# A change to a kernel

A Trainium2 kernel in raw Bass. Each change is traced through the code before it is run; then its result is given, and at the end why.

## The inputs

From the reference program:

~~~python
kernel_name = 'mk_gnn_preln_d2_gnn_r8_2dc41a'
~~~

The reference program's inputs, by name, type and shape:

~~~text
x: float32 [12500, 128]
src: int32 [400000]
dst: int32 [400000]
edge_attr_42: float32 [400000, 42]
edge_weight: float32 [400000]
node_vec: float32 [12500]
L0_gnn_w_rel1: float32 [10, 128, 128]
L0_gnn_root1: float32 [128, 128]
L0_gnn_b1: float32 [128]
L0_gnn_w_rel2: float32 [10, 128, 128]
L0_gnn_root2: float32 [128, 128]
L0_gnn_b2: float32 [128]
L1_gnn_W_l: float32 [128, 128]
L1_gnn_W_r: float32 [128, 128]
L1_gnn_att: float32 [4, 32]
L1_gnn_bias: float32 [128]
~~~

## The kernel

This version passes the check below. Parts that the changes do not touch are left out, as marked.

~~~python
from contextlib import ExitStack
import concourse.bass as bass
from concourse import mybir
F32 = mybir.dt.float32
BF16 = mybir.dt.bfloat16
I32 = mybir.dt.int32
ALU = mybir.AluOpType
ACT = mybir.ActivationFunctionType
AX = mybir.AxisListType.X
ds = bass.ds
P = 128
N = 12500
D = 128
E = 400000
NREL, ATTR, EMB = 10, 42, 16
H, C = 4, 32
SLOPE, EPS = 0.2, 1e-5
NT = -(-N // P)
LAST = N - (NT - 1) * P
TILES = E // P
G = 5
GROUPS = TILES // G
GE = G * P
# ... lines 24 to 30 left out
CH = 125
CT = TILES // CH
# ... lines 33 to 37 left out
W = D + H
TOP = max((NT - 1) * W, (SLOTS - 1) * G * W, TILES, NT * P)
WN = 12
KW = WN * NREL
WT = 10
TN = WN * WT
QT = -(-N // TN)
NW = QT * WT
UN = 10
QSTEPS = -(-(GROUPS + NW - 1) // UN) * UN
# ... lines 48 to 61 left out
PTOP = (QSLOTS - 1) * G * W * QPACK + GROUPS
XROWS = N - (QT - 1) * TN
LROWS = NT * P - (QT - 1) * TN
NB = QT // BT
LOCALS = 16
LATE = 5
BLOCK = 25
ROWS = BLOCK * G
NBLK = -(-(GROUPS + NT - 1) // BLOCK)
GW = G * W
HEADT = 3
LOW = 1.0e38
KEY = 1048576.0
# ... lines 75 to 81 stand in the diff
assert UN * READ_AT >= GROUPS - 1 + ALOOK and UN == ALOOK and QROUNDS == READ_AT + QT - 1 and QT == NB * BT
# ... lines 83 to 88 stand in the diff
    outer = ExitStack()
    spent = []
    def sem(name, brief=False):
        one = nc.alloc_semaphore(name)
        if brief:
            spent.append(one)
        return one
# ... lines 96 to 99 left out
    def sbuf(stack, name, shape, dt=F32):
        return stack.enter_context(nc.sbuf_tensor(name, shape, dt))
# ... lines 102 to 140 left out
    with outer:
        A_all = sbuf(outer, "A", [P, max(NT * W, QT * D)])
        A = A_all[:, 0:NT * W]
        local = sbuf(outer, "local", [P, LOCALS * 46 * G])
# ... lines 145 to 147 left out
        cols = sbuf(outer, "cols", [P, P])
# ... lines 149 to 159 left out
        class Relations:
# ... lines 161 to 173 left out
            def part(self, dve, n, h, step):
# ... lines 175 to 193 left out
                if step == 4:
                    v.tensor_scalar(self.rel[:, h * EB:(h + 1) * EB], self.top[:, :], -1.0, float(NREL), ALU.mult,
                                    ALU.add).then_inc(self.s_op, 1)
# ... lines 197 to 201 left out
            def key(self, dve, n, c):
                gate(dve, "dve", (self.s_turned, n + 1))
                nc.vector.scalar_tensor_tensor(key_f[:, ds(c * CH, CH)], dst_f[:, ds(c * CH, CH)], float(NREL), self.pk[:, 0:CH],
                                               ALU.mult, ALU.add).then_inc(self.s_key, 1)
        def prologue():
            with ExitStack() as st:
# ... lines 208 to 239 left out
                early = [range(q, min(q + 4, CT)) for q in range(0, CT, 4)]
# ... lines 241 to 246 left out
                s_x = [sem(f"t1_x_in{k}", True) for k in range(3)]
# ... lines 248 to 250 left out
                with nc.Block() as block:
# ... lines 252 to 261 left out
                    def tables_in(sp):
# ... lines 263 to 266 left out
                        sp.dma_start(base[:, :], base_dram.rearrange("(a s) -> a s", a=1).to_broadcast([P, PLANE])).then_inc(s_step, 16)
                        sp.dma_start(qbase[:, :], qbase_dram.rearrange("(a s) -> a s", a=1).to_broadcast([P, QPLANE])).then_inc(s_step, 16)
# ... lines 269 to 291 left out
                    def _(pool):
                        nc.gpsimd.iota(cols[:, :], [[1, P]], base=0, channel_multiplier=0, allow_small_or_imprecise_dtypes=True).then_inc(s_iota, 1)
                        nc.gpsimd.iota(rowid[:, :], [[0, 1]], base=0, channel_multiplier=1, allow_small_or_imprecise_dtypes=True).then_inc(s_iota, 1)
                        nc.gpsimd.iota(falling[:, :], [[-1, NREL]], base=NREL, channel_multiplier=0, allow_small_or_imprecise_dtypes=True).then_inc(s_iota, 1)
                        nc.gpsimd.iota(gnum, [[1, GROUPS]], base=0, channel_multiplier=0, allow_small_or_imprecise_dtypes=True).then_inc(s_iota, 1)
# ... lines 297 to 301 left out
                    def _(dve):
# ... lines 303 to 309 left out
                        def stats(b):
                            k = b % 2
                            dve.wait_ge(s_x[b % 3], 16 * (b // 3 + 1) + (16 if b == NB - 1 else 0))
# ... lines 313 to 405 left out
                    def _(act):
                        a = nc.scalar
                        xv = x[0:(QT - 1) * TN, :].rearrange("(i p) d -> p i d", p=TN)
                        def load_x(b):
# ... lines 410 to 414 left out
                            act.dma_start(xt[:, 0:n, :], xv[:, b * BT:b * BT + n, :]).then_inc(s_x[k], 16)
                            if n < BT:
                                act.dma_start(xin[k][0:XROWS, n * D:], x[(QT - 1) * TN:N, :]).then_inc(s_x[k], 16)
                        def deviation(b):
# ... lines 419 to 422 left out
                            a.activation(rs[k][:, 0, :], mv[k][:, :, 1], ACT.Sqrt, bias=eps[0:TN, 0:1]).then_inc(s_std, 1)
                        def rows(b):
# ... lines 425 to 428 left out
                            for q in range(BT):
                                last = a.activation(hb[k][:, q * W:q * W + D], xin[b % 3][:, q * D:(q + 1) * D], ACT.Relu,
                                                    scale=rs[k][:, 1, q:q + 1], bias=rs[k][:, 2, q:q + 1])
                            last.then_inc(s_hn, 1)
# ... lines 433 to 449 left out
                    def _(pe):
                        t = nc.tensor
                        def turn_early(of, base_n):
                            for n, q in enumerate(early):
                                if base_n + n >= 2:
                                    pe.wait_ge(s_pa, base_n + n - 1)
                                for j, c in enumerate(q):
                                    last = t.transpose(pz[(base_n + n) % 2][:, j * CH:(j + 1) * CH], of[:, c * P:(c + 1) * P], ident[0:CH, 0:CH])
                                last.then_inc(s_tz, 1)
                        def spread(n, of):
# ... lines 460 to 463 left out
                            t.matmul(psf[:, 512:GROUPS], ones[0:1, :], of[0:1, 512:GROUPS], start=True, stop=True).then_inc(s_psf, 1)
# ... lines 465 to 474 left out
                        pe.wait_ge(s_pa, 2 * len(early))
# ... lines 476 to 503 left out
        def rgcn_pass(name, first, following):
            with ExitStack() as st:
# ... lines 506 to 509 left out
                S = [sbuf(st, f"{name}_s{k}", [TN, NREL * W1]) for k in range(2)]
# ... lines 511 to 538 left out
                with nc.Block() as block:
# ... lines 540 to 637 left out
                    def _(dve):
# ... lines 639 to 645 left out
                        def mean(j, c, k):
# ... lines 647 to 664 left out
                            if here and k == 4:
# ... lines 666 to 669 left out
                                else:
                                    v.tensor_tensor(to, to, po, ALU.add).then_inc(s_add, 1)
# ... lines 672 to 677 left out
                        def body(j, c, chunk, early, steps_on=True):
# ... lines 679 to 682 left out
                            if early and not first:
                                columns = load(dve, DVE_, attcol, LOCALS * i, LOCALS, TILES - G)
                                for m in range(LOCALS):
                                    to = v.tensor_tensor(local[:, ds(G * LOCALS * i + G * m, G)], dst_f[:, ds(columns[m], G)],
                                                         base[:, ds(LOCALS * i + m, 1)].to_broadcast([P, G]), ALU.subtract)
                                to.then_inc(s_local, 1)
                            for k in range(UN):
                                if steps_on:
# ... lines 691 to 696 left out
                                    v.scalar_tensor_tensor(acc[k][:, :], acc[(k - 1) % ALOOK][:, :], cont[0:KW, ds(s, 1)], pg[bank(c, k)],
                                                           ALU.mult, ALU.add).then_inc(s_acc, 1)
# ... lines 699 to 705 left out
                        v.tensor_copy(colsp, cols[:, 0:KW]).then_inc(s_set, 1)
# ... lines 707 to 718 left out
                    def _(pe):
                        t = nc.tensor
                        def turn(odd, which, to):
                            for m, r in enumerate(which):
                                of = S[odd][:, r * W1:r * W1 + D] if r < NREL else own[odd]
                                last = t.transpose(to[:, m * TN:(m + 1) * TN], of, ident[0:TN, 0:TN])
                            last.then_inc(s_t, 1)
                        def mean(j, c, k):
# ... lines 727 to 737 left out
                            if here and k == 2:
# ... lines 739 to 741 left out
                                for r in range(parts):
                                    last = t.matmul(po, St[:, r * TN:(r + 1) * TN], wrel[:, r * D:(r + 1) * D], start=(r == 0), stop=(r == NREL - 1 and not first))
                                if first:
                                    last = t.matmul(po, then.ones[0:1, 0:TN], brow, start=False, stop=True)
                                last.then_inc(s_m, 1)
                        def body(j, c, chunk, early, steps_on=True):
# ... lines 748 to 751 left out
                            for k in range(UN):
                                if steps_on:
# ... lines 754 to 759 left out
                                    for q in range(G):
                                        last = t.matmul(pg[bank(c, k)], onehot[b][:, q * KW:(q + 1) * KW], gath[:, ds(to + q * W, W1)],
                                                        start=(q == 0), stop=(q == G - 1))
                                    last.then_inc(s_pe, 1)
# ... lines 764 to 771 left out
        class NextRows:
            def __init__(self, st, name, pT, pr, s_add, biasp):
# ... lines 774 to 782 left out
                self.s_x = [sem(f"y2_x_in{k}", True) for k in range(2)]
# ... lines 784 to 795 left out
            def dve(self, dve, j, c, k):
# ... lines 797 to 813 left out
                if here and k == 3:
                    gate(dve, "dve", (self.s_x[odd], 16 * half + 16))
                    dve.wait_ge(self.s_m, n + 1)
                    v.tensor_tensor(A_all[0:TN, ds(n * D, D)], self.po, self.xt[odd][:, :], ALU.add).then_inc(self.s_y, 1)
# ... lines 818 to 836 left out
            def sync(self, sp, j, c, k):
                n, odd, half, here, later = tile_at(j, c, 1)
                if here and k == 8:
                    if later:
                        gate(sp, "sp", (self.s_y, n - 1))
                    rows = XROWS if isinstance(n, int) and n == QT - 1 else TN
                    sp.dma_start(self.xt[odd][0:rows, :], x[ds(n * TN, rows), :]).then_inc(self.s_x[odd], 16)
# ... lines 844 to 850 left out
        class Attention:
# ... lines 852 to 914 left out
            def dve(self, dve, j, c, k):
# ... lines 916 to 931 left out
                if here and k == 1:
# ... lines 933 to 940 left out
                    v.tensor_tensor(to, to, self.biasp, ALU.add).then_inc(self.s_hn, 1)
# ... lines 942 to 963 left out
            def sync_first(self, sp):
                sp.dma_start(self.wt[:, 0:D], w_l).then_inc(self.s_w, 16)
                sp.dma_start(self.wt[:, W:W + D], w_r).then_inc(self.s_w, 16)
                sp.dma_start(self.biasb[:, :], bias.rearrange("(a d) -> a d", a=1).to_broadcast([P, D])).then_inc(self.s_b, 16)
                sp.wait_ge(self.s_zero, 1)
                with nc.allow_non_contiguous_dma(reason="one number a partition"):
                    for h in range(H):
                        sp.dma_start(self.heads[h * C:(h + 1) * C, h:h + 1], att[h:h + 1, :].rearrange("a c -> c a")).then_inc(self.s_head, 16)
            def sync(self, sp, j, c, k):
                n, odd, half, here, later = tile_at(j, c, 3)
                rows = LROWS if isinstance(n, int) and n == QT - 1 else TN
                if here and k == 3:
                    gate(sp, "sp", (self.s_hn, n + 1))
                    sp.dma_start(x1_dram[ds(n * TN, rows), :], A_all[0:rows, ds(n * D, D)]).then_inc(self.s_x1[odd], 16)
                n, odd, half, here, later = tile_at(j, c, 4)
                rows = LROWS if isinstance(n, int) and n == QT - 1 else TN
                if here and k == 1:
                    gate(sp, "sp", (self.s_y, n + 1))
                    sp.dma_start(xlw[ds(n * TN, rows), :], self.yb[odd][0:rows, 0:W]).then_inc(self.s_out[odd], 16)
                    sp.dma_start(xrw[ds(n * TN, rows), :], self.yb[odd][0:rows, W:2 * W]).then_inc(self.s_out[odd], 16)
# ... lines 984 to 987 left out
        def attention_pass():
            with ExitStack() as st:
# ... lines 990 to 994 left out
                away = sbuf(st, "a_away", [P, GE])
# ... lines 996 to 1001 left out
                V = [sbuf(st, f"a_v{k}", [P, GW]) for k in range(2)]
                into = [sbuf(st, f"a_into{k}", [P, GE]) for k in range(2)]
                attb = sbuf(st, "attb", [P, D])
                steps = sbuf(st, "steps", [1, 4 * PLANE], I32)
                done = sbuf(st, "done", [1, GROUPS], I32)
                here = sbuf(st, "a_here", [P, ROWS])
                loc = sbuf(st, "a_loc", [ROWS, P])
                S = sbuf(st, "a_s", [ROWS, H * P])
# ... lines 1010 to 1025 left out
                cint = sbuf(st, "a_cint", [ROWS, 2 * H])
                frow = sbuf(st, "a_frow", [1, H + 1])
                oneb = sbuf(st, "a_ones", [1, P])
                F = sbuf(st, "a_f", [P, H])
# ... lines 1030 to 1035 stand in the diff
                colp, attp = pcon[:, 0:P], pcon[:, P:P + D]
                px = [psum(st, f"a_px{k}", [P, 512])[:, 0:HEADT * W] for k in range(2)]
                py = [psum(st, f"a_py{k}", [P, 512])[:, 0:(G - HEADT) * W] for k in range(2)]
                pg = psum(st, "a_pg", [P, 512])
# ... lines 1040 to 1051 left out
                s_away, s_onto, s_pe, s_lk, s_lin = sem("a_away"), sem("a_onehot"), sem("a_multiplied"), sem("a_relu"), sem("a_lin")
                s_wt, s_sc = sem("a_weighted"), sem("a_scored")
                s_v, s_into, s_att2, s_add, s_scaled = sem("a_scaled"), sem("a_into"), sem("a_summed"), sem("a_added"), sem("a_rescaled")
                s_late = sem("a_scaled_late")
                s_turn, s_copy, s_link = sem("a_turned"), sem("a_copied"), sem("a_link")
# ... lines 1057 to 1062 stand in the diff
                def turned(j, n):
                    return s_turn, 6 * (j - 1) + n
                def copied(j, n):
                    return s_copy, 4 * (j - 1) + n
                def linked(j, n):
                    return s_link, LINK_F * (j - 1) + n
                def at_step(j, k):
                    score_on = (not isinstance(j, int)) or j < NBLK
                    soft_on = (not isinstance(j, int)) or 1 <= j <= NBLK
                    sum_on = (not isinstance(j, int)) or j >= 2
                    return BLOCK * j + k, BLOCK * j + (k - 2 * BLOCK), score_on, soft_on, sum_on
                def sums(j, b):
                    if isinstance(j, int) and j >= NBLK and b:
                        return px[0][:, 0:W]
                    return pg[:, 0:W]
                def blocks(eng, body):
                    for j in range(3):
                        body(j, j % 2)
                    for i in range(0, (NBLK - 3) // 2):
                        for half in range(2):
                            body(2 * i + (3 + half), (3 + half) % 2)
                    for j in range(NBLK, NBLK + 2):
                        body(j, j % 2)
                with nc.Block() as block:
                    @block.gpsimd
                    def _(pool):
# ... lines 1089 to 1099 left out
                            round_(i, False)
                        for n in range(1, 2 * BLOCK):
                            j, k = NBLK + n // BLOCK, n % BLOCK
                            b, u = (j % 2 + k) % 2, BLOCK * (j - 2) + k
# ... lines 1104 to 1110 stand in the diff
                            nc.gpsimd.tensor_tensor(v5[:, :, 0:D].rearrange("p t (h c) -> p t h c", h=H),
                                                    x5[:, :, 0:D].rearrange("p t (h c) -> p t h c", h=H),
                                                    e.rearrange("p t (h a) -> p t h a", a=1).to_broadcast([P, G, H, C]), ALU.mult)
                            nc.gpsimd.tensor_copy(v5[:, :, D:W], e).then_inc(s_late, 1)
                    @block.sync
                    def _(sp):
                        def stage_(g, k):
                            sp.dma_start(stage[k][:, :], src_i[:, ds(G * g, G)]).then_inc(s_i[k], 16)
                        def numbers(g, k):
                            sp.dma_start(dall[:, k * GW:k * GW + GE],
                                         dst.rearrange("(a e) -> a e", a=1)[:, ds(g * GE, GE)].to_broadcast([P, GE])).then_inc(s_d[k], 16)
# ... lines 1122 to 1130 left out
                        sp.dma_start(attb[:, :], att.rearrange("(a h) c -> a (h c)", a=1).to_broadcast([P, D])).then_inc(s_att, 16)
# ... lines 1132 to 1136 left out
                        def round_(i, first, last):
# ... lines 1138 to 1141 left out
                            for k in range(SLOTS):
# ... lines 1143 to 1147 left out
                                if not (last and k + SLOTS - 2 >= SLOTS):
                                    sp.wait_ge(s_d[(k + SLOTS - 2) % SLOTS], 16 * (i + 1 + (k + SLOTS - 2) // SLOTS))
                                    sp.sem_inc(s_num, 1)
                                if not last:
# ... lines 1152 to 1154 left out
                                if not (last and k > 0):
# ... lines 1156 to 1161 left out
                        upto, = load(sp, SP_, done, GROUPS - 1, 1, STEPS)
                        let_go(GROUPS - 1, SLOTS - 1, ROUNDS - 1, upto)
                        xv = x1_dram.rearrange("(i p) d -> p i d", p=P)
                        def residual(b):
                            sp.dma_start(xin[b % 3].rearrange("p (i d) -> p i d", d=D), xv[:, b * OB:(b + 1) * OB, :]).then_inc(s_x, 16)
                        def result(b):
                            full = OB if b < OUTS - 1 else OB - 1
                            r0 = b * OB * P
                            sp.dma_start(out[r0:r0 + full * P, :].rearrange("(i p) d -> p i d", p=P),
                                         res[b % 3][:, 0:full * D].rearrange("p (i d) -> p i d", d=D)).then_inc(s_o[b % 3], 16)
# ... lines 1172 to 1187 stand in the diff
                        def measure(s, gp1, at):
                            gate(act, "act", (s_num, count(gp1)))
                            a.activation(away[:, :], dall[:, ds(at, GE)], ACT.Abs, bias=minus[:, ds(s, 1)]).then_inc(s_away, 1)
                        def match(s, b):
                            act.wait_ge(s_away, s + 1)
                            a.activation(onto[b][:, :], away[:, :], ACT.Relu, scale=-1.0, bias=1.0).then_inc(s_onto, 1)
                        def fetch_xr(row, slot):
                            act.dma_start(xr[slot][:, :], xrw[ds(row, P), :]).then_inc(s_xr[slot], 16)
# ... lines 1196 to 1206 stand in the diff
                                    ahead = load(act, ACT_, steps, s + 2, 5, TOP)
                                    slots = load(act, ACT_, steps, s + (2 * PLANE + 2), 5, TOP)
                                    nodes = load(act, ACT_, steps, s + (PLANE + 3), 5, TOP)
                                if sum_on:
                                    if isinstance(j, int) and j == 2 and k == 0:
                                        for n in range(3):
                                            gp1, = load(act, ACT_, steps, n, 1, GROUPS)
                                            fetch_xj(gp1, n)
                                    if not (isinstance(j, int) and j == NBLK + 1 and k + 3 >= BLOCK):
                                        gp1 = back[k % 5]
                                        if not (isinstance(j, int) and j == 2 and k < 2):
                                            if isinstance(j, int) and j >= NBLK and not (j == NBLK and k < 3):
                                                act.wait_ge(s_late, BLOCK * (j - NBLK) + k - 2)
# ... lines 1220 to 1225 stand in the diff
                                    if not (first and k < 2):
                                        act.wait_ge(s_pe, s - 1)
                                    fetch_xr(row, (k + 3) % RING)
                                    act.wait_ge(s_onto, s + 2)
# ... lines 1230 to 1237 left out
                                    a.activation(lk[:, 0:HEADT, :], x3[:, :, 0:D], ACT.Relu)
                                    a.activation(lk[:, HEADT:G, :], y2[:, :, 0:D], ACT.Relu).then_inc(s_lk, 1)
# ... lines 1240 to 1244 left out
                                if soft_on:
                                    if k == 0:
                                        if not (isinstance(j, int) and j < 2):
                                            act.wait_ge(*turned(j - 1, TURN_LOC))
                                        a.activation(here[:, :], local[:, ds(ROWS * (j - 1), ROWS)], ACT.Copy).then_inc(s_copy, 1)
# ... lines 1250 to 1268 left out
                        for n in range(2):
                            gp1, = load(act, ACT_, steps, n, 1, GROUPS)
                            at, = load(act, ACT_, steps, n + 2 * PLANE, 1, (SLOTS - 1) * GW)
                            if n:
                                act.wait_ge(s_onto, n)
# ... lines 1274 to 1277 left out
                    def _(dve):
# ... lines 1279 to 1285 left out
                        def scale(j, u, k, b):
                            late = isinstance(u, int) and u > BLOCK * (NBLK - 2)
                            if late:
                                if k == 0:
                                    dve.wait_ge(*turned(j - 1, TURN_W))
# ... lines 1291 to 1298 stand in the diff
                                dve.wait_ge(s_att2, u - 1)
                            if k == 0:
                                dve.wait_ge(*turned(j - 1, TURN_W))
                            x5 = xj[k % RING][:, :].rearrange("p (t w) -> p t w", w=W)
                            v5 = V[b][:, :].rearrange("p (t w) -> p t w", w=W)
                            e = weight[:, k * G:(k + 1) * G, :]
                            v.tensor_tensor(v5[:, :, 0:D].rearrange("p t (h c) -> p t h c", h=H),
                                            x5[:, :, 0:D].rearrange("p t (h c) -> p t h c", h=H),
                                            e.rearrange("p t (h a) -> p t h a", a=1).to_broadcast([P, G, H, C]), ALU.mult)
                            v.tensor_copy(v5[:, :, D:W], e).then_inc(s_v, 1)
                            expand(u, b)
                        def expand(u, b):
                            v.tensor_tensor(into[b][:, :].rearrange("p (t n) -> p t n", t=G),
                                            colp.rearrange("p (a n) -> p a n", a=1).to_broadcast([P, G, P]),
                                            local[:, ds(u * G, G)].rearrange("p (t a) -> p t a", a=1).to_broadcast([P, G, P]),
                                            ALU.is_equal).then_inc(s_into, 1)
                        def ends_of_rows(j, k):
# ... lines 1316 to 1321 left out
                            if k == 3:
                                settle(j)
                                link(v.tensor_scalar(ap[:, 0:H * P].rearrange("p (h e) -> p h e", h=H)[:, :, 1:P],
                                                     ne[:, 0:P - 1].rearrange("p (a e) -> p a e", a=1).to_broadcast([ROWS, H, P - 1]),
                                                     -LOW, None, ALU.mult))
                                link(v.scalar_tensor_tensor(ok[:, :], two, float(P - 1), ok[:, :], ALU.is_le, ALU.mult))
                            if k == 4:
                                settle(j)
                                link(v.scalar_tensor_tensor(kk[:, :], two, KEY, ok[:, :], ALU.add, ALU.mult))
# ... lines 1331 to 1343 left out
                        def chains(j, k):
# ... lines 1345 to 1370 left out
                            if k == 13:
                                settle(j)
                                link(v.tensor_tensor(cin[:, 0, :], carry[:, 0, 0:ROWS], cont[:, 0:ROWS], ALU.add))
                                link(v.tensor_tensor(cin[:, 1, :], carry[:, 1, 1:ROWS + 1], cont[:, 1:ROWS + 1], ALU.add))
                                assert made[0] == LINK_CHAINS
                        def relative(j, k):
                            if k == 16:
# ... lines 1378 to 1380 left out
                                for h in range(H):
                                    m = M[:, h * P:(h + 1) * P]
                                    link(v.scalar_tensor_tensor(m, notf[:, :], cint[:, h:h + 1], m, ALU.add, ALU.max))
                            if k == 17:
                                settle(j)
                                for h in range(H):
                                    m = M[:, h * P:(h + 1) * P]
                                    link(v.scalar_tensor_tensor(m, notl[:, :], cint[:, H + h:H + h + 1], m, ALU.add, ALU.max))
                            if k == 18:
# ... lines 1390 to 1393 left out
                                assert made[0] == LINK_RELATIVE
                        def factor(j, k):
                            if k == 22:
# ... lines 1397 to 1399 left out
                                link(v.tensor_scalar(F[:, :], tp[:, 16:16 + H], -1.0, own[:, 0:1], ALU.add, ALU.mult))
                                settle(j)
                                link(v.tensor_scalar(F[:, :], F[:, :], 1.0, None, ALU.add))
                                assert made[0] == LINK_F
                        ending = Chain(dve, "o_chain")
                        def result(m):
                            Av = A[:, :].rearrange("p (i w) -> p i w", w=W)
# ... lines 1407 to 1426 stand in the diff
                                s, u, score_on, soft_on, sum_on = at_step(j, k)
                                b = (par + k) % 2
                                if sum_on:
                                    if k % 5 == 0:
# ... lines 1431 to 1433 left out
                                    if isinstance(j, int) and j == 2 and k == 0:
                                        scale(j, u, 0, b)
                                    if k == 0 and not (isinstance(j, int) and j == 2):
                                        dve.wait_ge(s_add, u)
                                        to = A[:, ds(tile, D)].rearrange("p (h c) -> p h c", h=H)
                                        v.tensor_tensor(to, to, F[:, :].rearrange("p (h a) -> p h a", a=1).to_broadcast([P, H, C]), ALU.mult)
                                        v.tensor_tensor(A[:, ds(tile + D, H)], A[:, ds(tile + D, H)], F[:, :], ALU.mult).then_inc(s_scaled, 1)
                                if sum_on:
                                    if k + 1 < BLOCK:
                                        scale(j, u + 1, k + 1, 1 - b)
                                    if k == 0 and not (isinstance(j, int) and j == 2):
                                        dve.wait_ge(s_scaled, j - 2)
                                    elif not (isinstance(j, int) and j == 2 and k == 0):
                                        dve.wait_ge(s_add, u)
                                    dve.wait_ge(s_att2, u + 1)
# ... lines 1449 to 1456 stand in the diff
                                    dve.wait_ge(s_lk, r + 1)
                                    v.tensor_tensor(lk, lk, attp.rearrange("p (a d) -> p a d", a=1).to_broadcast([P, G, D]), ALU.mult).then_inc(s_wt, 1)
                                    dve.wait_ge(s_wt, r + 1)
                                    v.tensor_reduce(score[at[0]][:, at[1] * G * H:(at[1] + 1) * G * H],
                                                    L[to][:, :].rearrange("p (t c) -> p t c", c=C), AX, ALU.add).then_inc(s_sc, 1)
# ... lines 1462 to 1468 left out
                        v.tensor_scalar(minus[:, :], base[:, :], rowid[:, 0:1], -1.0, ALU.add, ALU.mult).then_inc(s_set, 1)
                        v.tensor_copy(colp, cols[:, :]).then_inc(s_set, 1)
# ... lines 1471 to 1480 left out
                        dve.wait_ge(s_add, NBLK * BLOCK)
                        for m in range(2 * BLOCK, 2 * BLOCK + 3):
                            result(m)
                    @block.tensor
                    def _(pe):
                        t = nc.tensor
                        def body(j, par):
                            for k in range(BLOCK):
                                s, u, score_on, soft_on, sum_on = at_step(j, k)
                                first = isinstance(j, int) and j == 0
                                tail = isinstance(j, int) and j >= NBLK
                                b = (par + k) % 2
                                if soft_on:
# ... lines 1494 to 1498 left out
                                    if k == BLOCK - 1:
                                        pe.wait_ge(*copied(j, COPY_EXP))
                                        if tail:
                                            pe.wait_ge(s_late, BLOCK * (j - NBLK) + k)
                                        elif sum_on:
                                            pe.wait_ge(s_v, u + 1)
                                        for h in range(H):
                                            last = t.transpose(wp[:, h * ROWS:(h + 1) * ROWS], S[:, h * P:(h + 1) * P], ident[0:ROWS, 0:ROWS])
                                        last.then_inc(s_turn, 1)
                                if sum_on:
                                    if tail and not (j == NBLK and k == 0):
# ... lines 1510 to 1516 stand in the diff
                                        pe.wait_ge(s_add, u - 1)
                                    elif not (isinstance(j, int) and j == 2 and k == 0):
                                        pe.wait_ge(s_add, u)
                                    for q in range(G):
                                        last = t.matmul(sums(j, b), into[b][:, q * P:(q + 1) * P], V[b][:, q * W:(q + 1) * W],
                                                        start=(q == 0), stop=(q == G - 1))
                                    last.then_inc(s_att2, 1)
                                if score_on:
# ... lines 1525 to 1533 left out
                                    pe.wait_ge(s_onto, s + 1)
                                    pe.wait_ge(s_xr[k % RING], 16 * (BLOCK // RING * j + (k // RING + 1)))
                                    for q in range(G):
                                        to = px[b][:, q * W:(q + 1) * W] if q < HEADT else py[b][:, (q - HEADT) * W:(q - HEADT + 1) * W]
                                        last = t.matmul(to, onto[b][:, q * P:(q + 1) * P], xr[k % RING][:, :], start=False, stop=q in (HEADT - 1, G - 1))
                                    last.then_inc(s_pe, 1)
                                if soft_on:
                                    if k == 2:
                                        pe.wait_ge(s_sc, BLOCK * j)
                                        pe.wait_ge(s_lin, BLOCK * j)
                                        pe.wait_ge(*copied(j, COPY_LOC))
                                        for h in range(H):
                                            t.matmul(tp[0:ROWS, h * P:(h + 1) * P], score[1 - par][:, h::H], ident[:, :], start=True, stop=False)
                                            last = t.matmul(tp[0:ROWS, h * P:(h + 1) * P], lin[1 - par][:, h::H], ident[:, :], start=False, stop=True)
                                        last.then_inc(s_turn, 1)
                                    if k == 8:
                                        pe.wait_ge(*linked(j, LINK_ENDS))
                                        m3 = M[:, :].rearrange("p (h e) -> p h e", h=H)
                                        for n, x in enumerate((m3[:, :, 0], m3[:, :, P - 1], keys[:, 0:H], keys[:, H:2 * H])):
                                            last = t.transpose(tp[0:H, n * ROWS:(n + 1) * ROWS], x, ident[0:ROWS, 0:ROWS])
                                        last.then_inc(s_turn, 1)
# ... lines 1555 to 1599 left out
~~~

## The check

Each version is built for the chip and then run in the instruction-level simulator with its race detector on. The run must end, and the outputs must be finite and agree with the reference within bounds. A version can fail by a data race, a semaphore race, a deadlock, NaN or inf, wrong values, a read of memory that it has not written, or a refusal by the build. The simulator fills memory that was never written with NaN and refuses most reads of bytes that still belong to an earlier tile.

## Change 1, to the kernel above

~~~diff
--- before.py
+++ after.py
@@ -75,7 +75,8 @@
 RING = 5
 OB = 7
 OUTS = NT // OB
-OUT_AT = [6 + 3 * b for b in range(OUTS - 1)] + [2 * BLOCK]
+EARLY = 6
+OUT_AT = [OB * b + OB - 2 * BLOCK + 1 for b in range(EARLY)] + [1, 7, 13, 19, 26, 33, 40, 2 * BLOCK]
 assert E == TILES * P and TILES == GROUPS * G and GROUPS == ROUNDS * SLOTS and TILES == CH * CT
 assert 2 * UN % BANKS == 0 and BANKS < QLOOK
 assert GROUPS < QPACK and PTOP < 2 ** 24
@@ -83,6 +84,7 @@
 assert (QROUNDS - READ_AT - 6) % 2 == 0 and GROUPS % QSLOTS == FREED and QSLOTS == 2 * FREED
 assert NT == OUTS * OB and 3 * OB * D <= SLOTS * GW
 assert all(BLOCK * (NBLK - 2) + OUT_AT[b] >= GROUPS + OB * b + OB - 1 for b in range(OUTS))
+assert len(OUT_AT) == OUTS and BLOCK * (NBLK - 2) - 2 * BLOCK == GROUPS
 assert NBLK * BLOCK <= LOCALS * 46 <= PLANE and (NBLK - 3) % 2 == 0 and BLOCK % RING == 0
 def build(nc, x, src, dst, attr, w_rel1, root1, b1, w_rel2, root2, b2, w_l, w_r, att, bias, out,
           ytab, xltab, x1_dram, xj_dram, step_dram, base_dram):
@@ -1030,6 +1032,7 @@
                 own = sbuf(st, "a_own", [P, 1])
                 kept = sbuf(st, "a_kept", [P, H * ROWS])
                 den = sbuf(st, "o_den", [P, OB, H])
+                xearly = sbuf(st, "o_early", [P, OB * D])
                 xin = [gath[:, k * OB * D:(k + 1) * OB * D] for k in range(3)]
                 res = [dall[:, k * OB * D:(k + 1) * OB * D].bitcast(F32) for k in range(3)]
                 pcon = psum(st, "a_pcon", [P, 512])
@@ -1057,6 +1060,7 @@
                 s_x = sem("o_x_in")
                 s_o = [sem(f"o_stored{k}") for k in range(3)]
                 s_r = sem("o_ready")
+                s_xe, s_re, s_oe, s_drawn = sem("o_early_in"), sem("o_early_ready"), sem("o_early_stored"), sem("a_into_scalar")
                 TURN_LOC, TURN_S, TURN_ENDS, TURN_CARRIES, TURN_F, TURN_W = range(1, 7)
                 COPY_HERE, COPY_LOC, COPY_S, COPY_EXP = range(1, 5)
                 LINK_ENDS, LINK_CHAINS, LINK_RELATIVE, LINK_F = 11, 24, 35, 38
@@ -1104,7 +1108,7 @@
                             pool.wait_ge(s_xj[k % RING], 16 * (u // RING + 1))
                             pool.wait_ge(s_att2, u - 1)
                             if n == 1 or k == 0:
-                                pool.wait_ge(s_into, u + 1)
+                                pool.wait_ge(s_into, BLOCK * (NBLK - 2) + (n + 3) // 2)
                             x5 = xj[k % RING][:, :].rearrange("p (t w) -> p t w", w=W)
                             v5 = V[b][:, :].rearrange("p (t w) -> p t w", w=W)
                             e = kept[:, :].rearrange("p (h r) -> p r h", h=H)[:, k * G:(k + 1) * G, :]
@@ -1172,16 +1176,17 @@
                             if full < OB:
                                 sp.dma_start(out[(NT - 1) * P:N, :], res[b % 3][0:LAST, full * D:]).then_inc(s_o[b % 3], 16)
                         sp.wait_ge(s_pe, NBLK * BLOCK)
-                        residual(0)
-                        for b in range(OUTS):
+                        residual(EARLY)
+                        for b in range(EARLY, OUTS):
                             if b + 1 < OUTS:
-                                sp.wait_ge(s_x, 16 * (b + 1))
+                                sp.wait_ge(s_x, 16 * (b + 1 - EARLY))
                                 residual(b + 1)
-                            sp.wait_ge(s_r, b + 1)
+                            sp.wait_ge(s_r, b + 1 - EARLY)
                             result(b)
                         for k in range(3):
-                            mine = [b for b in range(OUTS) if b % 3 == k]
+                            mine = [b for b in range(EARLY, OUTS) if b % 3 == k]
                             sp.wait_ge(s_o[k], 16 * len(mine) + (16 if OUTS - 1 in mine else 0))
+                        sp.wait_ge(s_oe, 16 * EARLY)
                     @block.scalar
                     def _(act):
                         a = nc.scalar
@@ -1196,11 +1201,37 @@
                         def fetch_xj(gp1, slot):
                             gate(act, "act", (s_stored, count(gp1)))
                             act.dma_start(xj[slot][:, :], xjw[ds(gp1, 1), :, :].rearrange("a p c -> p (a c)")).then_inc(s_xj[slot], 16)
+                        def early(m):
+                            for b in range(EARLY):
+                                rows = slice(b * OB * P, (b + 1) * OB * P)
+                                if m == OUT_AT[b] - 3:
+                                    if b:
+                                        act.wait_ge(s_oe, 16 * b)
+                                    act.dma_start(xearly[:, :].rearrange("p (i d) -> p i d", d=D),
+                                                  x1_dram[rows, :].rearrange("(i p) d -> p i d", p=P)).then_inc(s_xe, 16)
+                                if m == OUT_AT[b] + 3:
+                                    act.wait_ge(s_re, b + 1)
+                                    act.dma_start(out[rows, :].rearrange("(i p) d -> p i d", p=P),
+                                                  xearly[:, :].rearrange("p (i d) -> p i d", d=D)).then_inc(s_oe, 16)
+                        def draw(n, b):
+                            u = BLOCK * (NBLK - 2) + n
+                            act.wait_ge(s_att2, u - 1)
+                            if n == 2:
+                                act.wait_ge(s_onto, NBLK * BLOCK + 2)
+                            else:
+                                act.wait_ge(s_drawn, n // 2 - 1)
+                            for t in range(G):
+                                last = a.activation(away[:, t * P:(t + 1) * P], colp, ACT.Abs, scale=-1.0, bias=local[:, u * G + t:u * G + t + 1])
+                            last.then_inc(s_away, 1)
+                            act.wait_ge(s_away, NBLK * BLOCK + 2 + n // 2)
+                            a.activation(into[b][:, :], away[:, :], ACT.Relu, scale=-1.0, bias=1.0).then_inc(s_drawn, 1)
                         def body(j, par):
                             for k in range(BLOCK):
                                 s, u, score_on, soft_on, sum_on = at_step(j, k)
                                 first = isinstance(j, int) and j == 0
                                 b = (par + k) % 2
+                                if sum_on:
+                                    early(u - BLOCK * (NBLK - 2))
                                 if sum_on and k % 5 == 0:
                                     back = load(act, ACT_, steps, u + 3, 5, GROUPS)
                                 if score_on and k % 5 == 0:
@@ -1220,6 +1251,10 @@
                                             else:
                                                 gate(act, "act", (s_v, u - 1))
                                         fetch_xj(gp1, (k + 3) % RING)
+                                    if isinstance(j, int) and j >= NBLK:
+                                        n = BLOCK * (j - NBLK) + k + 1
+                                        if n % 2 == 0 and n < 2 * BLOCK:
+                                            draw(n, (NBLK + n) % 2)
                                 if score_on:
                                     gp1, at, row = ahead[k % 5], slots[k % 5], nodes[k % 5]
                                     at, row = within(at, (SLOTS - 1) * GW), within(row, (NT - 1) * P)
@@ -1291,8 +1326,9 @@
                                     dve.wait_ge(s_late, BLOCK - 1)
                                 if k == 0 or u == BLOCK * (NBLK - 2) + 1:
                                     v.tensor_copy(kept[:, :], wp[:, 0:H * ROWS])
-                                dve.wait_ge(s_att2, u - 1)
-                                expand(u, b)
+                                if (u - BLOCK * (NBLK - 2)) % 2:
+                                    dve.wait_ge(s_att2, u - 1)
+                                    expand(u, b)
                                 return
                             dve.wait_ge(s_xj[k % RING], 16 * (BLOCK // RING * j + (k // RING - 2 * BLOCK // RING + 1)))
                             if not (isinstance(j, int) and j == 2 and k < 2):
@@ -1407,20 +1443,28 @@
                             for b in range(OUTS):
                                 sums = Av[:, b * OB:(b + 1) * OB, :]
                                 r, k = res[b % 3], b % 3
+                                soon = b < EARLY
                                 if m == OUT_AT[b]:
                                     ending(v.tensor_scalar(den[:, :, :], sums[:, :, D:W], 1e-16, None, ALU.add))
                                     ending(v.reciprocal(den[:, :, :], den[:, :, :]))
-                                if m == OUT_AT[b] + 1:
-                                    if b == 0:
+                                if m == OUT_AT[b] + 1 and soon:
+                                    Ah = sums[:, :, 0:D].rearrange("p i (h c) -> p i h c", h=H)
+                                    ending(v.tensor_tensor(Ah, Ah, den[:, :, :].rearrange("p i (h a) -> p i h a", a=1).to_broadcast([P, OB, H, C]), ALU.mult))
+                                if m == OUT_AT[b] + 2 and soon:
+                                    dve.wait_ge(s_xe, 16 * (b + 1))
+                                    early = xearly[:, :].rearrange("p (i d) -> p i d", d=D)
+                                    v.tensor_tensor(early, sums[:, :, 0:D], early, ALU.add).then_inc(s_re, 1)
+                                if m == OUT_AT[b] + 1 and not soon:
+                                    if b == EARLY:
                                         dve.wait_ge(s_away, NBLK * BLOCK + 2)
-                                    if b >= 3:
-                                        dve.wait_ge(s_o[k], 16 * (b // 3))
+                                    if b >= EARLY + 3:
+                                        dve.wait_ge(s_o[k], 16 * ((b - EARLY) // 3))
                                     ending(v.tensor_tensor(r.rearrange("p (i h c) -> p i h c", i=OB, h=H),
                                                            sums[:, :, 0:D].rearrange("p i (h c) -> p i h c", h=H),
                                                            den[:, :, :].rearrange("p i (h a) -> p i h a", a=1).to_broadcast([P, OB, H, C]),
                                                            ALU.mult))
-                                if m == OUT_AT[b] + 2:
-                                    dve.wait_ge(s_x, 16 * (b + 1))
+                                if m == OUT_AT[b] + 2 and not soon:
+                                    dve.wait_ge(s_x, 16 * (b + 1 - EARLY))
                                     v.tensor_tensor(r, r, xin[k], ALU.add).then_inc(s_r, 1)
                         def body(j, par):
                             for k in range(BLOCK):
@@ -1449,8 +1493,7 @@
                                     v.tensor_tensor(A[:, ds(tile, W)], sums(j, b), A[:, ds(tile, W)], ALU.add).then_inc(s_add, 1)
                                     if k == BLOCK - 1 and not (isinstance(j, int) and j == NBLK + 1):
                                         scale(j + 1, u + 1, 0, 1 - b)
-                                    if isinstance(j, int) and j >= NBLK:
-                                        result(BLOCK * (j - NBLK) + k)
+                                    result(BLOCK * (j - NBLK) + k)
                                 if (k > 0 and score_on) or (k == 0 and soft_on):
                                     to, at, r = 1 - b, (par, k - 1) if k else (1 - par, BLOCK - 1), s - 1
                                     lk = L[to][:, :].rearrange("p (t d) -> p t d", t=G)
@@ -1510,7 +1553,13 @@
                                         pe.wait_ge(s_late, BLOCK * (j - NBLK) + k)
                                     else:
                                         pe.wait_ge(s_v, u + 1)
-                                    pe.wait_ge(s_into, u + 1)
+                                    n = u - BLOCK * (NBLK - 2)
+                                    if n < 2:
+                                        pe.wait_ge(s_into, u + 1)
+                                    elif n % 2:
+                                        pe.wait_ge(s_into, BLOCK * (NBLK - 2) + (n + 3) // 2)
+                                    else:
+                                        pe.wait_ge(s_drawn, n // 2)
                                     if tail and j == NBLK and k == 0:
                                         pe.wait_ge(s_lin, NBLK * BLOCK)
                                     if tail and not (j == NBLK and k == 0):
~~~

### Trace

1. Hunks in order.
- `OUT_AT` becomes six negative entries plus eight later ones, with `EARLY = 6`. A new assert is added.
- New SBUF tile `xearly` [128, 896] and semaphores `s_xe, s_re, s_oe, s_drawn`.
- Pool's `s_into` count is rewritten.
- SP stores only b = 6..13, and finally waits on `s_oe`.
- ACT gains `early` (loads and stores through `xearly`) and `draw` (builds `into[b]` from `colp`, `local`, `away`).
- DVE `scale` expands only for odd n in the tail. `result` gains the `soon` path, writing A in place, and is called at every sum step.
- PE waits on `s_into` or `s_drawn` by parity.

2. Constants. NT = 98, GROUPS = 625, NBLK = ceil(722/25) = 29, BLOCK*(NBLK-2) = 675, OUTS = 14. `OUT_AT` = -42, -35, -28, -21, -14, -7, 1, 7, 13, 19, 26, 33, 40, 50, which is 14 entries. 675 - 50 = 625, so the new assert holds. The older assert: b=0 gives 633 >= 631; b=6 gives 676 >= 673; b=9 gives 694 >= 694; b=12 gives 715 >= 715; b=13 gives 725 >= 722. The build asserts close.

3. Is `result(BLOCK * (j - NBLK) + k)` safe for every j? `blocks` runs plain Python ranges, so j is always an int and m = u - 675. In-place scaling of A at m = -42 is u = 633. The assert's bound puts tiles 0..6 complete by u = 631, and the add of step u waited for `s_add` u, so every earlier add has landed. Later adds and F scalings go to `tile`, past those rows. No live sum is overwritten.

4. DVE internals. `ending(v.tensor_scalar(den...))` followed directly by a reciprocal of `den` shows that `ending` must itself order consecutive links; its body is not printed. The new Ah multiply is wrapped in `ending`, so the add at m+2 reads a finished Ah on the same footing. The add then waits `s_xe` 16*(b+1) and increments `s_re`.

5. `xearly` by hand.
- b=0: load at m=-45, DVE add at -40, store at -39 after `s_re` >= 1.
- b=1: load at -38 after `s_oe` >= 16.
- b=5: load at -10 after `s_oe` >= 80, store at -4 after `s_re` >= 6.

Each semaphore has one DMA in flight, as the Trainium skill's DMA page asks (two DMAs sharing a count can meet a wait early). SP ends on 96 = 16*6. Rows 0..5375 of `out` belong to ACT and the rest to SP, so they are disjoint. The ordering of `x1_dram` writes before this pass lies in lines left out; the old `residual` waited only on `s_pe`, which names no such write.

6. Can ACT hang on `s_re`? At step u it needs DVE's step u-1 `result`, which needs the PE sum of u-1. That needs `xj` fetched by ACT three steps earlier and score inputs from ACT steps already finished. No printed edge points to a later ACT instruction.

7. SP and late results. `s_x`: b=6 waits 16 before `residual(8)`. `s_r` counts from 1. DVE b=9 waits `s_o[0]` 16, b=12 waits 32, and b=13 waits `s_o[1]` 32 (b=7 and 10). Final totals are 48, 64 and 32, with the extra 16 on k=1 for b=13's second DMA. `res` still waits `s_away` 727, now at b == EARLY. Counts close.

8. `s_into`. Every u <= 675 expands, giving 676. Then n=1 gives 677, n=3 gives 678, and odd n gives 675+(n+3)/2. PE waits exactly that. Pool at n=25 waits 689, which is n=25's own expand, issued after the `kept` copy; n=1 waits 677. No wait exceeds what is produced.

9. `draw`. Parity: `(NBLK + n) % 2` is 1 for even n. DVE's b = (j+k)%2 is 54%2 = 0 at n=25 and 1 at n=26, so the buffer agrees. Reuse of `into[1]`: n=2 waits `s_att2` 676, which covers matmul 675, its last reader. `away`: n=2 waits `s_onto` 727, then `s_away` 728; n=4 waits `s_drawn` 1, then 729; n=48 waits 23, then 751. The last `match` call is in lines left out; the old DVE wait on `s_away` 727 fixes the measure count, and `act.wait_ge(s_onto, s + 2)` at s=724 shows one match per earlier measure, so 727 follows if the last is matched too. PE waits `s_drawn` n//2: 1 at n=2, 24 at n=48.

10. Values. relu(1 - |local - col|) on integers in fp32 is exactly the one-hot of `is_equal`, with the same (t, n) layout. The highest column is 724*5+4 = 3624, below 3680. `bias` is a [128,1] SBUF operand, `colp` is a PSUM read by ACT, and the output is SBUF: all legal.

11. Hang through `draw`? ACT step n-1 waits for the sum of step n-2. That sum needs draw n-2, already issued, and pool's V. The sum of odd n-1 needs DVE's expand, issued one DVE step earlier. ACT's draw precedes its soft copies, so a PE wait at step p deadlocks only if the copy sits at ACT step p+2 or later. The copy steps shown (`COPY_HERE` at k=0) do not; the others are left out.

12. Can ACT and DVE touch one PSUM bank together? `colp` and `attp` share `pcon`. Draw(n) waits for matmul u-2; DVE's expand of u-1 waits for matmul u-3, and nothing orders it against draw(n). Both read `colp`. The Trainium skill's PSUM page says an ACT read and a DVE read of one bank and quadrant at once raise a collision on silicon. So this is a real overlap, though neither side writes. The check speaks of unordered accesses with a bank conflict among them, and whether read against read is counted is not shown. This suspicion stays open.

13. Space and semaphores. `xearly` adds 3584 bytes per partition and four semaphores are added; neither total can be formed from the printed lines.

14. Weighing. Counts, parity, reuse and values all close. The riskiest new write is ACT's into `into[1]`, closed by `act.wait_ge(s_att2, u - 1)`. The remaining danger ranks as: the ACT/DVE read overlap on `pcon` (B), then unseen space (H). The forecast is a pass, with B as the main alternative.

Verdict before the run: it passes the check (chance of passing: 64 in 100).

### Result

The version failed with a data race.

~~~text
PsumBankConflict: PSUM bank conflict (core 0): Activation READ(a_pcon) and the earlier DVE READ(a_pcon) both use PSUM bank 0, partitions 0-31, and nothing orders them: the earlier instruction is DVE instruction #17287 and engine Activation is only synchronized with DVE instructions through #17279.
Prior Instruction I-350676 : DVE TensorTensor wait:S[a_relu]>=725 out=[dt.float32@a_relu0_set:[[640, 128], [1, 640]]] in=[dt.float32@a_relu0_set:[[640, 128], [1, 640]], dt.float32@a_pcon_set+128:[[512, 128], [0, 5], [1, 128]]] op=AluOpType.mult  update:S[a_weighted]++1
Current Instruction I-335389 : ACT Activation wait:S[a_onehot]>=727 out=[dt.float32@a_away_set:[[640, 128], [1, 128]]] in=[dt.float32@a_pcon_set:[[512, 128], [1, 128]], dt.float32@local_set+3385:[[3680, 128], [1, 1]], -1, 0] func=ActivationFunctionType.Abs 
~~~

## Trying a fix

Step 12 found this overlap on `a_pcon`. The DVE side here is the last `attp` product (`a_relu` 725); the Activation side is `draw(2)`, `local` column 3385 = 677*5. Every draw must leave that bank; SBUF `cols`, the source of `colp`, holds the same numbers without further waits.

~~~diff
--- before.py
+++ after.py
@@ -1222,5 +1222,5 @@
                                 act.wait_ge(s_drawn, n // 2 - 1)
                             for t in range(G):
-                                last = a.activation(away[:, t * P:(t + 1) * P], colp, ACT.Abs, scale=-1.0, bias=local[:, u * G + t:u * G + t + 1])
+                                last = a.activation(away[:, t * P:(t + 1) * P], cols[:, :], ACT.Abs, scale=-1.0, bias=local[:, u * G + t:u * G + t + 1])
                             last.then_inc(s_away, 1)
                             act.wait_ge(s_away, NBLK * BLOCK + 2 + n // 2)
~~~

After the patch `draw` touches only SBUF, so neither the `attp` product nor `expand` can meet it in `a_pcon`. `cols` is allocated in `outer`, filled in the prologue and copied into `colp`, so values, counts and space stay as they were. The risk is a left-out write to `cols`, or a fault in the later tail that this stop hid, such as a wait lost with the even expands. The printed counts close, so a pass is likelier. Chance of passing: 84 in 100.

The patched version passed the check.

The run confirms that with `cols[:, :]` in `draw` the version passes; the patched version was not run on a chip. The patch cures the fault: ACT no longer reads `a_pcon` there, and no wait is added. It gives up neither an overlap nor a part of the change, and the printed lines show no other place to mend. The forecast's left-out write to `cols` was a named risk, and the run bears out none.

## Why change 1 failed

The deciding rule comes from the message and the Trainium skill's PSUM page: two engines on one bank and quadrant must be ordered, reads against reads included. The wait on `s_att2` that lets DVE go on to the multiply also releases ACT's draw, so it orders neither against the other. Before change 1 the printed ACT lines did not read `pcon`; only DVE did. On a chip an overlap raises `PSUM_COLLISION` and mostly returns wrong data to readers, by that page.

The trace in hindsight. Step 12 found the shared bank but left it open because "whether read against read is counted is not shown". The PSUM page lists a ScalarE read with a VectorE read as raising the error, so step 14 should have forecast B, which it already ranked first among the dangers, instead of a pass. The printed check names data races but no bank conflicts, so step 12's "The check speaks of unordered accesses with a bank conflict among them" had no support there; it is the message that shows the run counts them.

Step 12 also paired `draw` only with DVE's `expand`. Following `attp` to the multiply after the add at k = 0 would have shown the reported pair. The `expand` pair looks unordered by the printed lines too, though the message names only the multiply; the patched version has neither, since `draw` no longer reads the bank.

Step 3 is slightly off: m = -42 computes `den`; the in-place multiply is at `OUT_AT[b] + 1`, m = -41, u = 634. Its conclusion stands. Three smaller slips change no conclusion either. In step 7, b = 6 waits `s_x` 16 before `residual(7)`, not `residual(8)`. In step 9, j + k at n = 25 is 30 + 0, not 54, with the same parity. In step 10, the highest column that `draw` reads is 723·5 + 4 = 3619, at n = 48; 3624 belongs to DVE's `expand` at n = 49.

Step 11's bound is also one step late for a PE wait that stands before the sum's matmul, such as `pe.wait_ge(*copied(j, COPY_EXP))`. A copy at ACT step p+1, where p+1 is odd, already comes after a `draw` that waits for matmul p. The copy steps that would decide this are left out; the patched version ran to its end, so no such deadlock arose in that run.

To carry over. When work moves from DVE to ACT and keeps a constant operand in PSUM, list every access by another engine to that bank in the same quadrants, at other columns too. Either find what orders each against the ACT read, or let ACT read the constant from SBUF, as the patch does; two unordered reads can still collide.
